# A change to a kernel

A Trainium2 kernel in raw Bass. Each change is traced through the code before it is run; then its result is given, and at the end why.

## The inputs

From the reference program:

~~~python
kernel_name = 'mk_recurrent_d1_jaxref_r8_e1f749'
~~~

The reference program's inputs, by name, type and shape:

~~~text
L0_attn_hidden_states: float32 [4, 256, 512]
L0_attn_in_proj_w: float32 [18560, 512]
L0_attn_conv_w: float32 [10240, 1, 4]
L0_attn_conv_b: float32 [10240]
L0_attn_dt_bias: float32 [128]
L0_attn_D: float32 [128]
L0_attn_norm_w: float32 [8192]
L0_attn_out_proj_w: float32 [512, 8192]
L0_ffn_gate_w: float32 [16, 512]
L0_ffn_u: float32 [896, 512]
L0_ffn_g: float32 [896, 512]
L0_ffn_d: float32 [512, 896]
~~~

## The kernel

This version passes the check below. Parts that the changes do not touch are left out, as marked.

~~~python
from contextlib import ExitStack
import numpy as np
import concourse.bass as bass
from concourse import mybir
ALU = mybir.AluOpType
ACT = mybir.ActivationFunctionType
F32 = mybir.dt.float32
F32R = mybir.dt.float32r
U32 = mybir.dt.uint32
P = 128
T = 1024
H = 512
KT = H // P
NH, HD = 128, 64
G = 8
GH = NH // G
NTT = T // P
NX = 10
NGP = 8
NOP = 8
GROUP_PIECES = NX + NGP + NOP
NE, FI = 16, 56
NF = NE * FI // P
NCP = NX * 5
EPS = 1e-5
STG = 4
WXS = 3
PHASE1 = [[("x", 0, m) for m in range(3, NX)], [("x", 1, m) for m in range(3, NX)]]
GATE_PIECES = [("g", 0, i) for i in range(NGP)]
OUT_PIECES = [("o", 0, i) for i in range(NOP)]
SEQ = []
for _i, _x in enumerate(PHASE1[0]):
    SEQ += [_x, GATE_PIECES[_i]]
SEQ += [GATE_PIECES[7]]
SEQ += OUT_PIECES + [("x", 1, m) for m in range(3)]
SEQ += PHASE1[1]
SEQ += [("x", 2, m) for m in range(3)]
POS = {p: i for i, p in enumerate(SEQ)}
NPIECE = len(SEQ)
assert NPIECE % STG == 0
DTV = 4 + 2 * G
INIT = 12
AHEAD = 3
C_ID, C_TRI, C_NGT, C_A, C_IOTA, C_RC, CW = 0, 128, 512, 640, 768, 784, 784 + 1024
def constants():
    c = np.zeros((P, CW), np.float32)
    i = np.arange(P)
    le = (i[:, None] <= i[None, :]).astype(np.float32)
    c[:, C_ID:C_ID + P] = np.eye(P)
    c[:, C_TRI:C_TRI + 3 * P] = np.concatenate([le, np.ones((P, P)), le], 1)
    c[:, C_NGT:C_NGT + P] = -(i[:, None] > i[None, :]).astype(np.float32)
    c[:, C_A:C_A + NH] = -(np.arange(NH) + 1)
    c[:, C_IOTA:C_IOTA + NE] = np.arange(NE)
    rc = np.zeros((P, 2, 4, P), np.float32)
    for part in range(2):
        for h in range(4):
            rc[2 + 4 * part + h, :, h, :] = -1.0
    c[:, C_RC:C_RC + 1024] = rc.reshape(P, 1024)
    return c
def selector():
    return (np.arange(NE)[:, None] == np.arange(NE * FI)[None, :] // FI).astype(np.float32)
def build(nc, hid, wstream, wdt, cparams, nweight, dtb, dvec, rw, consts, sel, out):
    with ExitStack() as ctx:
        def sb(name, shape, dt=F32):
            return ctx.enter_context(nc.sbuf_tensor(name, shape, dt))
        def psum(name, shape):
            return ctx.enter_context(nc.psum_tensor(name, shape, F32))
        def sem(name):
            return ctx.enter_context(nc.semaphore(name))
        cs_rows = nc.dram_tensor("cs_rows", [2, NTT, NH, P], F32).ap()
        cs_cols = nc.dram_tensor("cs_cols", [4, 2, NH, 3, P], F32).ap()
        dt_scr = nc.dram_tensor("dt_scr", [P, G, 2, P], F32).ap()
        xT_hi = sb("xT_hi", [P, KT, T], F32R)
        xT_lo = sb("xT_lo", [P, KT, T], F32R)
        stg = sb("stg", [P, STG, H])
        wx_hi = sb("wx_hi", [P, WXS, KT, P], F32R)
        wx_lo = sb("wx_lo", [P, WXS, KT, P], F32R)
        wg_hi = sb("wg_hi", [P, 2, KT, H], F32R)
        wg_lo = sb("wg_lo", [P, 2, KT, H], F32R)
        wo_hi = sb("wo_hi", [P, NOP, H], F32R)
        wo_lo = sb("wo_lo", [P, NOP, H], F32R)
        acc = sb("acc", [P, NTT, H])
        xdt = sb("xdt", [P, 4, GH * HD])
        bc = sb("bc", [P, 2, H])
        gm = sb("gm", [P, 2, 3, P])
        decay = sb("decay", [P, 2, 3, 4, P])
        rowt = [sb(f"rowt{i}", [NE, 2, 4, P], F32R) for i in range(2)]
        colt = [sb(f"colt{i}", [10, 3, P], F32R) for i in range(2)]
        conv = sb("conv", [P, 3, H])
        th = sb("th", [P, 2, H])
        xc = sb("xc", [P, 2, H])
        yg = sb("yg", [P, 2, 2, GH * HD])
        yT_hi = sb("yT_hi", [P, NOP, P], F32R)
        yT_lo = sb("yT_lo", [P, NOP, P], F32R)
        cst = sb("cst", [P, C_A])
        dtg = sb("dtg", [P, 2, NTT, GH])
        cpar = sb("cpar", [P, NCP])
        cps = sb("cps", [P, NX, 5])
        nwt = sb("nwt", [P, NOP])
        junk = sb("junk", [P, H], mybir.dt.bfloat16)
        ssq = sb("ssq", [P, 2, 2, 2])
        msq = sb("msq", [P, 2, 2])
        rstd = sb("rstd", [P, 2, 2])
        mhalf = sb("mhalf", [P, NTT])
        st6 = sb("st6", [P, NTT, 6])
        mv2 = sb("mv2", [P, NTT, 2])
        ident_b = sb("ident_b", [P, P], mybir.dt.bfloat16)
        mask_b = sb("mask_b", [P, P], mybir.dt.bfloat16)
        ident = cst[:, C_ID:C_ID + P]
        tri3 = cst[:, C_TRI:C_TRI + 3 * P]
        ngt = cst[:, C_NGT:C_NGT + P]
        pj = [psum(f"pj{i}", [P, H]) for i in range(2)]
        seg = psum("seg", [P, 3, H])
        xbank = [pj[0][:, :], pj[1][:, :], seg[:, 2, :]]
        gbank = [pj[1][:, :], pj[0][:, :]]
        yb = psum("yb", [P, H])
        tb = psum("tb", [P, H])
        ob = psum("ob", [P, H])
        fbank = [[pj[0][:, :], pj[1][:, :]], [seg[:, 0, :], seg[:, 1, :]]]
        tbank = [tb[:, :], yb[:, :], ob[:, :]]
        names = """consts tail pw xn_st xn_v xn_p xn xn_T xT_hi xT_lo wdt_hi wdt_lo pdt dt_raw dt_T z sp_a sp_e sp_l dtv dt_scr cs_p
            cs_hi cs_lo scr init hi lo cpar cps nw dtload pj tap conv tanh silu xt xdt bc_prod gm
            segs exp w y xD u sg yg sq ms rstd yT yhi ylo o acc frl rt_q rt_c rt_p rt_e rt_d rt_x rt_s rt_T
            rt_hi rt_lo selr fp fth fa fhi flo fo fot fr outs xre""".split()
        S = {n: sem("s_" + n) for n in names}
        s_load = [sem(f"s_load{i}") for i in range(STG)]
        s_hid = [sem(f"s_hid{i}") for i in range(NTT)]
        s_rc = [sem(f"s_rc{i}") for i in range(2)]
        def grown(g, half, per, k):
            return g * (2 * per) + (half * per + k)
        def at(g, half, per, k):
            return grown(g, half, per, k) + 1
        def pieces_until(g, p):
            if p[0] == "x" and p[1] == 0 and p[2] < AHEAD:
                return g * NPIECE + (p[2] + 1)
            return g * NPIECE + (AHEAD + POS[p] + 1)
        def piece_source(g, p):
            kind, half, i = p
            if kind == "x":
                return (g + half // 2) * GROUP_PIECES + i
            return g * GROUP_PIECES + (i + (NX if kind == "g" else NX + NGP))
        def piece_dest(p, hi_lo):
            kind, _, i = p
            if kind == "x":
                return (wx_hi, wx_lo)[hi_lo][:, i % WXS].rearrange("p k c -> p (k c)")
            if kind == "g":
                return (wg_hi, wg_lo)[hi_lo][:, i // KT, i % KT, :]
            return (wo_hi, wo_lo)[hi_lo][:, i, :]
        FFN0 = G * GROUP_PIECES
        K0 = AHEAD + G * NPIECE - AHEAD
        FSEQ = [("x", 0, i) for i in range(2 * NF)] + [("o", 0, i) for i in range(NF)] \
            + [("x", 1, i) for i in range(2 * NF)]
        FPOS = {p: i for i, p in enumerate(FSEQ)}
        def f32(ap):
            return ap.bitcast(F32)
        block = ctx.enter_context(nc.Block())
        dA = decay[:, 0].rearrange("p b h l -> p (b h l)")[:, 0:NTT * NH].rearrange("p (t h) -> p t h", t=NTT)
        dtall = xdt[:, 0]
        tmp1 = xdt[:, 1]
# ... lines 160 to 163 left out
        dtb_t = ygf[:, 2560:2560 + NH]
        d_t = gm[:, 0, 0, :]
        extra = ygf[:, 2816:2816 + (C_RC - C_A)]
        rcr = conv[0:10, 0:2].rearrange("p a b -> p (a b)")
# ... lines 168 to 172 left out
        wT_lo = yT_lo[0:NE].rearrange("p a b -> p (a b)")
        selraw = decay[0:NE, 0].rearrange("p b h l -> p (b h l)")[:, 0:NE * FI]
        rw_raw = bc[:, 0, 0:KT * NE]
        rt = gm[:, :, :, :].rearrange("p a b c -> p (a b c)")
# ... lines 177 to 190 left out
        def _(sp):
            for i in range(NTT):
                nc.sync.dma_start(acc[:, i, :], hid[i * P:(i + 1) * P, :]).then_inc(s_hid[i], 16)
                if i == 0:
                    nc.sync.dma_start(cst[:, :], consts[:, 0:C_A]).then_inc(S["consts"], 16)
                    nc.sync.dma_start(wdt_raw, wdt).then_inc(S["pw"], 16)
            nc.sync.dma_start(dtb_t, dtb).then_inc(S["tail"], 16)
            nc.sync.dma_start(d_t, dvec).then_inc(S["tail"], 16)
            nc.sync.dma_start(extra, consts[:, C_A:C_RC]).then_inc(S["tail"], 16)
            nc.sync.dma_start(rcr, consts[0:10, C_RC:CW]).then_inc(S["tail"], 16)
            nc.sync.dma_start(cpar[:, :], cparams[0]).then_inc(S["cpar"], 16)
            for k in range(AHEAD):
# ... lines 203 to 210 left out
            sp.wait_ge(S["scr"], 8 * 16)
            sp.wait_ge(S["init"], INIT)
            def load_piece(g, p):
                k = AHEAD + POS[p]
                sp.wait_ge(S["lo"], g * NPIECE + max(k - STG + 1, 1))
                nc.sync.dma_start(stg[:, k % STG, :],
                                  wstream[bass.ds(piece_source(g, p), 1)].rearrange("o p c -> (o p) c")
                                  ).then_inc(s_load[k % STG], 16)
            def load_exponents(g, half, n):
                b, q = n // 4, n % 4
                bb = 2 * half + b
                sp.wait_ge(S["segs"], at(g, half, 8, max(n - 1, 0)))
                h0 = g * GH + 4 * q
                nc.sync.dma_start(f32(rowt[n % 2][0:2]), cs_rows[:, 2 * bb:2 * bb + 2, bass.ds(h0, 4), :]
                                  ).then_inc(s_rc[n % 2], 16)
                for part in range(2):
                    nc.sync.dma_start(f32(colt[n % 2][2 + 4 * part:6 + 4 * part]),
                                      cs_cols[bb, part, bass.ds(h0, 4), :, :]).then_inc(s_rc[n % 2], 16)
# ... lines 229 to 259 left out
            nc.sync.dma_start(selraw, sel).then_inc(S["frl"], 16)
            nc.sync.dma_start(iota, consts[:, C_IOTA:C_IOTA + NE]).then_inc(S["frl"], 16)
            sp.wait_ge(S["xD"], at(G, 0, 8, 0))
            for i in range(NTT):
# ... lines 264 to 275 left out
        def _(pe):
            for name in "pj xt bc_prod segs y yT o".split():
                nc.tensor.sem_inc(S[name], 1)
            def product(dst, hi_w, lo_w, hi_x, lo_x, first, last):
                nc.tensor.matmul(dst, hi_w, hi_x, start=first, stop=False)
                nc.tensor.matmul(dst, hi_w, lo_x, start=False, stop=False)
                return nc.tensor.matmul(dst, lo_w, hi_x, start=False, stop=last)
            pe.wait_ge(S["consts"], 16)
            for i in range(NTT):
                pe.wait_ge(S["xn"], i + 1)
                if i >= 3:
                    pe.wait_ge(S["xT_lo"], i - 2)
                for k in range(KT):
                    mm = nc.tensor.transpose(tbank[i % 3][:, k * P:(k + 1) * P], acc[:, i, k * P:(k + 1) * P], ident)
                mm.then_inc(S["xn_T"], 1)
            pe.wait_ge(S["wdt_lo"], 1)
# ... lines 292 to 298 left out
            for i in range(2):
                pe.wait_ge(S["dt_raw"], i + 1)
                for t in range(4):
                    mm = nc.tensor.transpose(seg[:, i, t * P:(t + 1) * P], xc[:, i, t * P:(t + 1) * P], ident)
                mm.then_inc(S["dt_T"], 1)
            pe.wait_ge(S["dtv"], 3)
            for i in range(NTT):
                mm = nc.tensor.matmul(seg[:, i // 4, (i % 4) * P:(i % 4 + 1) * P], dA[:, i, :], tri3[:, 0:P],
                                      start=True, stop=True)
                if i % 4 == 3:
                    mm.then_inc(S["cs_p"], 1)
            for b in range(4):
                mm = nc.tensor.matmul(seg[:, 2, b * P:(b + 1) * P], dA[:, 2 * b, :], ngt, start=True, stop=True)
            mm.then_inc(S["cs_p"], 1)
            pe.wait_ge(S["z"], 2)
            pe.wait_ge(S["cs_lo"], 3)
            pe.wait_ge(S["init"], INIT)
            def x_chunk(g, half, m):
                pe.wait_ge(S["lo"], pieces_until(g, ("x", half, m)))
                if m < 2:
                    pe.wait_ge(S["sg"], at(g, half, 8, 0))
                elif m == 2:
                    pe.wait_ge(S["exp"], at(g, half, 8, 0))
                else:
                    pe.wait_ge(S["conv"], at(g, half, 3 * NX, 3 * (m - 2)))
                tok = slice(half * H, (half + 1) * H)
                for k in range(KT):
                    mm = product(xbank[m % 3], wx_hi[:, m % WXS, k, :], wx_lo[:, m % WXS, k, :],
                                 xT_hi[:, k, tok], xT_lo[:, k, tok], k == 0, k == KT - 1)
                mm.then_inc(S["pj"], 1)
            def x_turn(g, half, j):
                pe.wait_ge(S["silu"], at(g, half, NX, j + 3))
                if j == 0:
                    pe.wait_ge(S["u"], at(g, half, 8, 0))
                else:
                    pe.wait_ge(S["xdt"], at(g, half, 8, j))
                for t in range(4):
                    mm = nc.tensor.transpose(yb[:, t * P:(t + 1) * P], xc[:, j % 2, t * P:(t + 1) * P], ident)
                mm.then_inc(S["xt"], 1)
            def bc_products(g, half):
                pe.wait_ge(S["silu"], at(g, half, NX, 2))
                pe.wait_ge(S["exp"], at(g, half, 8, 0))
                for b in range(2):
                    t0 = 2 * b * P
                    nc.tensor.matmul(seg[:, b, 0:2 * P], bc[:, 0, t0:t0 + P], bc[:, 1, t0:t0 + 2 * P],
                                     start=True, stop=True)
                    mm = nc.tensor.matmul(seg[:, b, 2 * P:3 * P], bc[:, 0, t0 + P:t0 + 2 * P],
                                          bc[:, 1, t0 + P:t0 + 2 * P], start=True, stop=True)
                mm.then_inc(S["bc_prod"], 1)
            def exponents(g, half, n):
                if n == 0:
                    pe.wait_ge(S["gm"], at(g, half, 2, 2))
                    pe.wait_ge(S["conv"], at(g, half, 3 * NX, 27))
                pe.wait_ge(S["exp"], at(g, half, 8, n))
                pe.wait_ge(s_rc[n % 2], grown(g, half, 4 * 48, 48 * (n // 2 + 1)))
                for blk in range(3):
                    masked = blk != 1
                    mm = nc.tensor.matmul(seg[:, blk, :], colt[n % 2][:, blk, :],
                                          rowt[n % 2][0:10, min(blk, 1)].rearrange("k h l -> k (h l)"),
                                          start=True, stop=not masked)
                    if masked:
                        mm = nc.tensor.matmul(seg[:, blk, :].rearrange("p (h l) -> p h l", h=4), ident_b[:, :],
                                              mask_b[:, :].unsqueeze(1).to_broadcast([P, 4, P]),
                                              start=False, stop=True)
                mm.then_inc(S["segs"], 1)
            def gate_chunk(g, half, n, ks=range(KT)):
                o, t = (n // 2) % 2, 4 * half + 2 * (n // 4) + n % 2
                if ks[0] == 0:
                    if half == 0 and n in (0, 2):
                        pe.wait_ge(S["lo"], pieces_until(g, ("g", 0, 4 * o + 3)))
                    if n < 2:
                        pe.wait_ge(S["conv"], at(g, half, 3 * NX, 3 * (8, 10)[n]))
                    else:
                        pe.wait_ge(S["sg"], at(g, half, 8, n - 1))
                for k in ks:
                    mm = product(gbank[n % 2], xT_hi[:, k, t * P:(t + 1) * P], xT_lo[:, k, t * P:(t + 1) * P],
                                 wg_hi[:, o, k, :], wg_lo[:, o, k, :], k == 0, k == KT - 1)
                if ks[-1] == KT - 1:
                    mm.then_inc(S["pj"], 1)
            def scan(g, half, n):
                b, q = n // 4, n % 4
                pe.wait_ge(S["w"], at(g, half, 8, n + 1))
                if n == 0:
                    pe.wait_ge(S["xdt"], at(g, half, 8, 8))
                else:
                    pe.wait_ge(S["u"], at(g, half, 8, n))
                for h in range(4):
                    cols = slice((4 * q + h) * HD, (4 * q + h + 1) * HD)
                    o0, o1 = slice(h * HD, (h + 1) * HD), slice(256 + h * HD, 256 + (h + 1) * HD)
                    nc.tensor.matmul(yb[:, o0], decay[:, n % 2, 0, h, :], xdt[:, 2 * b, cols], start=True, stop=True)
                    nc.tensor.matmul(yb[:, o1], decay[:, n % 2, 1, h, :], xdt[:, 2 * b, cols], start=True, stop=False)
                    mm = nc.tensor.matmul(yb[:, o1], decay[:, n % 2, 2, h, :], xdt[:, 2 * b + 1, cols],
                                          start=False, stop=True)
                mm.then_inc(S["y"], 1)
            def y_turn(g, half, b, done, c, r):
                if r == 0 and c == 0:
                    pe.wait_ge(S["yg"], at(g, half, 8, 4 if done else 0))
                pe.wait_ge(S["ylo"], at(g, half, 8, done + 2 * c + r))
                for i in range(4):
                    col = (4 * r + i) * P
                    mm = nc.tensor.transpose(tb[:, i * P:(i + 1) * P], yg[:, b, c, col:col + P], ident)
                mm.then_inc(S["yT"], 1)
            def out_proj(g, half, done, c, ks=range(NOP)):
                if ks[0] == 0:
                    pe.wait_ge(S["ylo"], at(g, half, 8, done + 2 * c + 2))
                    pe.wait_ge(S["acc"], at(g, half, 4, done // 2 + c))
                    if half == 0 and done:
                        pe.wait_ge(S["lo"], pieces_until(g, ("o", 0, 7)))
                for k in ks:
                    mm = product(ob[:, :], yT_hi[:, k, :], yT_lo[:, k, :], wo_hi[:, k, :], wo_lo[:, k, :],
                                 k == 0, k == NOP - 1)
                if ks[-1] == NOP - 1:
                    mm.then_inc(S["o"], 1)
            with nc.tensor.Fori(0, G) as g:
                for half in range(2):
                    for m in range(NX):
# ... lines 415 to 464 left out
            def expert_weights():
                pe.wait_ge(S["rt_s"], 1)
                pe.wait_ge(S["exp"], at(G, 0, 8, 0))
                for i in range(NTT):
                    mm = nc.tensor.transpose(seg[0:NE, i // 4, (i % 4) * P:(i % 4 + 1) * P], wr[:, i, :], ident)
                mm.then_inc(S["rt_T"], 1)
                pe.wait_ge(S["rt_hi"], 2)
                pe.wait_ge(S["rt_lo"], 2)
                pe.wait_ge(S["selr"], 1)
# ... lines 474 to 507 left out
        def _(act):
# ... lines 509 to 529 left out
            for i in range(3):
                act.wait_ge(S["cs_p"], i + 1)
                nc.scalar.activation(cs_hi_t[:, 4 * i:4 * i + 4, :],
                                     seg[:, i, :].rearrange("p (t l) -> p t l", t=4), ACT.Copy
                                     ).then_inc(S["cs_hi"], 1)
            def split_hi(g, p, need_pj=None, need_o=None):
                k = AHEAD + POS[p]
                act.wait_ge(s_load[k % STG], g * (16 * NPIECE // STG) + 16 * (k // STG + 1))
                if need_pj is not None:
                    act.wait_ge(S["pj"], need_pj)
                if need_o is not None:
                    act.wait_ge(S["o"], need_o)
                nc.scalar.activation(piece_dest(p, 0), stg[:, k % STG, :], ACT.Copy).then_inc(S["hi"], 1)
            act.wait_ge(S["dtv"], DTV)
            nc.scalar.dma_start(dt_scr, drg).then_inc(S["dt_scr"], 16)
            act.wait_ge(S["init"], INIT)
            act.wait_ge(S["cs_hi"], 3)
            act.wait_ge(S["scr"], 8 * 16)
            def tap(g, half, m):
                act.wait_ge(S["pj"], at(g, half, 18, m + 1))
                act.wait_ge(S["silu"], at(g, half, NX, max(m - 2, 0)))
                if half == 0 and m == 0:
                    act.wait_ge(S["cps"], g + 1)
                nc.scalar.activation(conv[:, m % 3, :], xbank[m % 3], ACT.Identity,
                                     bias=cps[:, m, 4:5], scale=cps[:, m, 3:4]).then_inc(S["tap"], 1)
            def x_tanh(g, half, m):
                act.wait_ge(S["conv"], at(g, half, 3 * NX, 3 * (m + 1)))
                if m < 2:
                    act.wait_ge(S["yg"], at(g, half, 8, 0))
                else:
                    act.wait_ge(S["silu"], at(g, half, NX, m - 1))
                nc.scalar.activation(th[:, m % 2, :], conv[:, m % 3, :], ACT.Tanh).then_inc(S["tanh"], 1)
            def gate_tanh(g, half, n):
                act.wait_ge(S["pj"], at(g, half, 18, NX + n + 1))
                if n < 2:
                    act.wait_ge(S["silu"], at(g, half, NX, 9 + n))
                else:
                    act.wait_ge(S["yg"], at(g, half, 8, n - 1))
                nc.scalar.activation(th[:, n % 2, :], gbank[n % 2], ACT.Tanh, scale=0.5).then_inc(S["tanh"], 1)
            def decays(g, half, n):
                act.wait_ge(S["segs"], at(g, half, 8, n + 1))
                act.wait_ge(S["y"], at(g, half, 8, max(n - 1, 0)))
                nc.scalar.activation(decay[:, n % 2].rearrange("p b h l -> p (b h l)"),
                                     seg[:, :, :].rearrange("p b c -> p (b c)"), ACT.Exp).then_inc(S["exp"], 1)
            def square(g, half, n):
                b, o, c = n // 4, (n // 2) % 2, n % 2
                act.wait_ge(S["yg"], at(g, half, 8, n + 1))
                act.wait_ge(S["ms"], at(g, half, 4, 2 if b else 0))
                act.wait_ge(S["sq"], at(g, half, 8, n))
                nc.scalar.activation(junk[:, :], yg[:, b, c, o * H:(o + 1) * H], ACT.Square,
                                     accum_out=ssq[:, b, c, o:o + 1]).then_inc(S["sq"], 1)
            def y_hi(g, half, done, c, r):
                act.wait_ge(S["yT"], at(g, half, 8, done + 2 * c + r + 1))
                act.wait_ge(S["o"], at(g, half, 4, done // 2 + c))
                if half == 0 and done == 4:
                    act.wait_ge(S["nw"], 16 * g + 16)
                for i in range(4):
                    k = 4 * r + i
                    ins = nc.scalar.activation(yT_hi[:, k, :], tb[:, i * P:(i + 1) * P], ACT.Copy,
                                               scale=nwt[:, k:k + 1])
                ins.then_inc(S["yhi"], 1)
            with nc.scalar.Fori(0, G) as g:
                for half in range(2):
                    todo = list(SEQ[(0, 26)[half]:(15, 33)[half]])
                    tap(g, half, 0)
                    for m in range(NX):
                        if m < 9:
                            tap(g, half, m + 1)
                        if m in (1, 3):
                            y_hi(g, half, 0, 0, m // 2)
                        if m == 8:
                            y_hi(g, half, 0, 1, 0)
                        for p in todo[:(2, 1)[half]]:
                            if p[0] == "x":
                                split_hi(g, p, need_pj=at(g, half, 18, p[2] - WXS + 1))
                            else:
                                split_hi(g, p, need_pj=at(g, half, 18, 0))
                        todo = todo[(2, 1)[half]:]
                        x_tanh(g, half, m)
                    assert not todo
                    todo = list(SEQ[(15, 33)[half]:(26, 36)[half]])
                    decays(g, half, 0)
                    y_hi(g, half, 0, 1, 1)
                    for n in range(8):
                        if n < 7:
                            decays(g, half, n + 1)
                        gate_tanh(g, half, n)
                        if n >= 4:
                            y_hi(g, half, 4, n // 2 - 2, n % 2)
                        if n >= 2 and n % 2 == 0:
                            square(g, half, n - 2)
                            square(g, half, n - 1)
                        for p in todo[:2 if n else 0]:
                            if p[0] == "o":
                                split_hi(g, p, need_o=at(g, half, 4, 2))
                            else:
                                split_hi(g, p, need_pj=at(g, half, 18, NX))
                        todo = todo[2 if n else 0:]
                    square(g, half, 6)
                    square(g, half, 7)
            act.wait_ge(S["frl"], 48)
            act.wait_ge(S["sg"], at(G, 0, 8, 0))
            nc.scalar.activation(rwh.rearrange("p k e -> p (k e)"), rw_raw, ACT.Copy).then_inc(S["rt_hi"], 1)
            act.wait_ge(S["xt"], at(G, 0, 8, 0))
            for i in range(2):
                act.wait_ge(S["rt_q"], i + 1)
                nc.scalar.activation(xc[0:NE, i, :], seg[0:NE, i, :], ACT.Copy).then_inc(S["rt_c"], 1)
            y_hi(G, 0, 0, 0, 0)
            y_hi(G, 0, 0, 0, 1)
# ... lines 639 to 642 left out
            def ffn_split(kind, half, j):
                k = K0 + FPOS[(kind, half, j)]
                act.wait_ge(s_load[k % STG], 16 * (k // STG + 1))
                if kind == "x" and (half or j >= WXS):
                    prev = 2 * NF * half + j - WXS if j >= WXS else 2 * NF - 1
                    act.wait_ge(S["fp"], 3 * (prev // 2) + prev % 2 + 1)
                nc.scalar.activation(piece_dest((kind, 0, j), 0), stg[:, k % STG, :], ACT.Copy).then_inc(S["hi"], 1)
            act.wait_ge(S["yg"], at(G, 0, 8, 0))
            for half in range(2):
                for f in range(NF):
# ... lines 653 to 657 left out
                    if e == 0:
                        act.wait_ge(S["rt_T"], 1)
                        act.wait_ge(S["o"], at(G, 0, 4, 2))
                        nc.scalar.activation(wT_hi[:, :], seg[0:NE, 0:2, :].rearrange("p b c -> p (b c)"), ACT.Copy
                                             ).then_inc(S["rt_hi"], 1)
                    for j in (2 * f + WXS, 2 * f + WXS + 1):
                        if j < 2 * NF:
                            ffn_split("x", half, j)
# ... lines 666 to 683 left out
        def _(pool):
# ... lines 685 to 692 left out
            def split_lo(k_value, p, k):
                pool.wait_ge(S["hi"], k_value)
                nc.gpsimd.tensor_tensor(piece_dest(p, 1), stg[:, k % STG, :], f32(piece_dest(p, 0)),
                                        ALU.subtract).then_inc(S["lo"], 1)
            nc.gpsimd.memset(f32(wo_hi[:, 1:, :]), 0.0).then_inc(S["init"], 1)
            nc.gpsimd.memset(f32(wo_lo[:, 1:, :]), 0.0).then_inc(S["init"], 1)
            pool.wait_ge(S["xn_T"], NTT)
            nc.gpsimd.memset(acc[:, :, :], 0.0).then_inc(S["init"], 1)
            for k in range(AHEAD):
                split_lo(k + 1, ("x", 0, k), k)
            pool.wait_ge(S["dtv"], 3)
            pool.wait_ge(S["wdt_lo"], 1)
            nc.gpsimd.memset(yg[:, 1, :, :], 0.0).then_inc(S["init"], 1)
            pool.wait_ge(S["init"], INIT)
            def d_term(g, half, b, o):
                pool.wait_ge(S["xdt"], at(g, half, 8, 8))
                pool.wait_ge(S["yT"], at(g, half, 8, 4 if b else 0))
                pool.wait_ge(S["sq"], at(g, half, 8, 0))
                for c in range(2):
                    src = xdt[:, 2 * b + c, o * H:(o + 1) * H].rearrange("p (h d) -> p h d", d=HD)
                    r = dtg[:, 1, 4 * half + 2 * b + c, 8 * o:8 * o + 8].unsqueeze(2).to_broadcast([P, 8, HD])
                    nc.gpsimd.tensor_tensor(yg[:, b, c, o * H:(o + 1) * H].rearrange("p (h d) -> p h d", d=HD),
                                            src, r, ALU.mult).then_inc(S["xD"], 1)
            def inverse_rms(g, half, b):
                first = b == 1
                pool.wait_ge(S["ms"], at(g, half, 4, 2 if first else 4))
                pool.wait_ge(S["acc"], at(g, half, 4, 0))
                nc.gpsimd.tensor_tensor(rstd[:, b, :], msq[:, b, :], mhalf[:, 0:2], ALU.pow
                                        ).then_inc(S["rstd"], 1)
            with nc.gpsimd.Fori(0, G) as g:
                for half in range(2):
                    todo = list(range((0, 26)[half], (15, 33)[half]))
                    for m in range(NX):
                        for i in todo[:(2, 1)[half]]:
                            split_lo(g * NPIECE + (AHEAD + i + 1), SEQ[i], AHEAD + i)
                        todo = todo[(2, 1)[half]:]
                        if m == 2:
                            inverse_rms(g, half, 1)
                    todo = list(range((15, 33)[half], (26, 36)[half]))
                    pool.wait_ge(S["dt_scr"], 16)
                    d_term(g, half, 0, 0)
                    for n in range(8):
# ... lines 735 to 738 left out
                        if n == 4:
                            d_term(g, half, 1, 1)
                        for i in todo[:2 if n else 0]:
                            split_lo(g * NPIECE + (AHEAD + i + 1), SEQ[i], AHEAD + i)
                        todo = todo[2 if n else 0:]
                        if n == 5:
                            inverse_rms(g, half, 0)
# ... lines 746 to 750 left out
        def _(dve):
            for name in "conv silu xdt gm w u sg yg ms ylo acc".split():
                nc.vector.sem_inc(S[name], 1)
            nc.vector.memset(ssq[:, :, :, :], 0.0).then_inc(S["init"], 1)
            nc.vector.memset(nwt[:, :], 1.0).then_inc(S["init"], 1)
            def tile_stats(i):
                dve.wait_ge(s_hid[i], 16)
                nc.vector.bn_stats(st6[:, i, :], acc[:, i, :]).then_inc(S["xn_st"], 1)
                dve.wait_ge(S["xn_st"], 2 * i + 1)
                nc.vector.bn_aggr(mv2[:, i, :], st6[:, i, :]).then_inc(S["xn_st"], 1)
                dve.wait_ge(S["xn_st"], 2 * i + 2)
                nc.vector.tensor_scalar(mv2[:, i, 1:2], mv2[:, i, 1:2], EPS, None, ALU.add).then_inc(S["xn_v"], 1)
            def tile_normalize(i):
                dve.wait_ge(S["xn_p"], i + 2)
                nc.vector.tensor_scalar(acc[:, i, :], acc[:, i, :], mv2[:, i, 0:1], mv2[:, i, 1:2],
                                        ALU.subtract, ALU.mult).then_inc(S["xn"], 1)
            def tile_lo(i):
                dve.wait_ge(S["xT_hi"], i + 1)
                sl = slice(i * P, (i + 1) * P)
                nc.vector.tensor_tensor(xT_lo[:, :, sl], tbank[i % 3].rearrange("p (k t) -> p k t", k=KT),
                                        f32(xT_hi[:, :, sl]), ALU.subtract).then_inc(S["xT_lo"], 1)
            for i in range(NTT + 3):
                if i < NTT:
                    tile_stats(i)
                if 1 <= i <= NTT:
                    tile_normalize(i - 1)
                if i >= 3:
                    tile_lo(i - 3)
            dve.wait_ge(S["wdt_hi"], 1)
            nc.vector.tensor_tensor(wo_lo[:, 0, :], wdt_raw, f32(wo_hi[:, 0, :]), ALU.subtract
                                    ).then_inc(S["wdt_lo"], 1)
            dve.wait_ge(S["consts"], 16)
            nc.vector.tensor_copy(ident_b[:, :], ident).then_inc(S["init"], 1)
            nc.vector.tensor_scalar(mask_b[:, :], tri3[:, 0:P], 1e9, -1e9, ALU.mult, ALU.add).then_inc(S["init"], 1)
            dve.wait_ge(S["tail"], 64)
            for i in range(2):
                nc.vector.tensor_copy(rowt[i][0:10].rearrange("k c h l -> k (c h l)"), rcr).then_inc(S["init"], 1)
                nc.vector.tensor_scalar(colt[i][:, :, :].rearrange("k c l -> k (c l)"), rcr[:, 0:3 * P], 0.0, 1.0,
                                        ALU.mult, ALU.add).then_inc(S["init"], 1)
            for i in range(2):
                dve.wait_ge(S["dt_T"], i + 1)
                nc.vector.tensor_tensor(dtall[:, 512 * i:512 * i + 512].rearrange("p (t h) -> p t h", t=4),
                                        seg[:, i, :].rearrange("p (t h) -> p t h", t=4),
                                        dtb_t.unsqueeze(1).to_broadcast([P, 4, NH]), ALU.add).then_inc(S["z"], 1)
            dve.wait_ge(S["sp_l"], 1)
            dve.wait_ge(S["z"], 2)
            nc.vector.scalar_tensor_tensor(out=tmp2, in0=dtall, scalar=0.0, in1=tmp1, op0=ALU.max, op1=ALU.add
                                           ).then_inc(S["dtv"], 1)
            dve.wait_ge(S["dtv"], 1)
            nc.vector.tensor_scalar(tmp1, tmp2, 0.001, 100.0, ALU.max, ALU.min).then_inc(S["dtv"], 1)
            dve.wait_ge(S["dtv"], 2)
            nc.vector.tensor_tensor(dA, tmp1.rearrange("p (t h) -> p t h", t=NTT),
                                    extra[:, 0:NH].unsqueeze(1).to_broadcast([P, NTT, NH]), ALU.mult
                                    ).then_inc(S["dtv"], 1)
            for i in range(3):
                dve.wait_ge(S["cs_hi"], i + 1)
                nc.vector.tensor_tensor(cs_lo_t[:, 4 * i:4 * i + 4, :], seg[:, i, :].rearrange("p (t l) -> p t l", t=4),
                                        f32(cs_hi_t[:, 4 * i:4 * i + 4, :]), ALU.subtract).then_inc(S["cs_lo"], 1)
            nc.vector.reciprocal(tmp2, tmp1).then_inc(S["dtv"], 1)
            dve.wait_ge(S["dtv"], 4)
            for gi in range(G):
# ... lines 812 to 814 left out
                nc.vector.tensor_tensor(drg[:, gi, 1, :].rearrange("p (t h) -> p t h", t=NTT),
                                        tmp2.rearrange("p (t h) -> p t h", t=NTT)[:, :, hs],
                                        d_t[:, hs].unsqueeze(1).to_broadcast([P, NTT, GH]),
                                        ALU.mult).then_inc(S["dtv"], 1)
            def conv_taps(g, half, m):
                x = xbank[m % 3].rearrange("p (b t) -> p b t", b=2)
                y = conv[:, m % 3, :].rearrange("p (b t) -> p b t", b=2)
                dve.wait_ge(S["tap"], at(g, half, NX, m + 1))
                for s in (1, 2, 3):
                    if s > 1:
                        dve.wait_ge(S["conv"], at(g, half, 3 * NX, 3 * m + s - 1))
                    nc.vector.scalar_tensor_tensor(out=y[:, :, s:], in0=x[:, :, 0:256 - s],
                                                   scalar=cps[:, m, 3 - s:4 - s], in1=y[:, :, s:],
                                                   op0=ALU.mult, op1=ALU.add).then_inc(S["conv"], 1)
            def x_silu(g, half, m):
                dve.wait_ge(S["tanh"], at(g, half, 18, m + 1))
                dve.wait_ge(S["conv"], at(g, half, 3 * NX, 3 * m + 3))
                if m < 2:
                    dst = bc[:, m, :]
                    dve.wait_ge(S["bc_prod"], at(g, half, 1, 0))
                else:
                    dst = xc[:, m % 2, :]
                    dve.wait_ge(S["xt"], at(g, half, 8, max(m - 3, 0)))
                nc.vector.scalar_tensor_tensor(out=dst, in0=th[:, m % 2, :], scalar=1.0, in1=conv[:, m % 3, :],
                                               op0=ALU.add, op1=ALU.mult).then_inc(S["silu"], 1)
            def x_times_dt(g, half, j):
                dve.wait_ge(S["xt"], at(g, half, 8, j + 1))
                if j == 0:
                    if half == 0:
                        dve.wait_ge(S["dtload"], 16 * g + 16)
                    dve.wait_ge(S["y"], at(g, half, 8, 0))
                    dve.wait_ge(S["xD"], at(g, half, 8, 0))
                dt = dtg[:, 0, 4 * half:4 * half + 4, 2 * j:2 * j + 2].unsqueeze(3).to_broadcast([P, 4, 2, HD])
                nc.vector.tensor_tensor(xdt[:, :, j * P:(j + 1) * P].rearrange("p t (h d) -> p t h d", h=2),
                                        yb[:, :].rearrange("p (t h d) -> p t h d", t=4, h=2), dt, ALU.mult
                                        ).then_inc(S["xdt"], 1)
            def mask_products(g, half, b):
                dve.wait_ge(S["bc_prod"], at(g, half, 1, 1))
                dve.wait_ge(S["w"], at(g, half, 8, 0))
                nc.vector.tensor_tensor(gm[:, b].rearrange("p k l -> p (k l)"), seg[:, b, 0:3 * P], tri3, ALU.mult
                                        ).then_inc(S["gm"], 1)
            def block_weights(g, half, n):
                dve.wait_ge(S["exp"], at(g, half, 8, n + 1))
                if n == 0:
                    dve.wait_ge(S["gm"], at(g, half, 2, 2))
                d = decay[:, n % 2]
                nc.vector.tensor_tensor(d, d, gm[:, n // 4].unsqueeze(2).to_broadcast([P, 3, 4, P]), ALU.mult
                                        ).then_inc(S["w"], 1)
            def gate_silu(g, half, n):
                dve.wait_ge(S["tanh"], at(g, half, 18, NX + n + 1))
                nc.vector.scalar_tensor_tensor(out=th[:, n % 2, :], in0=th[:, n % 2, :], scalar=1.0,
                                               in1=gbank[n % 2], op0=ALU.add, op1=ALU.mult
                                               ).then_inc(S["sg"], 1)
            def add_scan(g, half, n):
                b, q = n // 4, n % 4
                dve.wait_ge(S["y"], at(g, half, 8, n + 1))
                dve.wait_ge(S["xD"], at(g, half, 8, 4 * b + 2 * (q // 2) + 2))
                dst = yg[:, b, :, q * 256:(q + 1) * 256]
                nc.vector.tensor_tensor(dst, yb[:, :].rearrange("p (c x) -> p c x", c=2), dst, ALU.add
                                        ).then_inc(S["u"], 1)
            def apply_gate(g, half, n):
                b, o, c = n // 4, (n // 2) % 2, n % 2
                dve.wait_ge(S["u"], at(g, half, 8, (n // 2) * 2 + 2))
                dve.wait_ge(S["sg"], at(g, half, 8, n + 1))
                dst = yg[:, b, c, o * H:(o + 1) * H]
                nc.vector.tensor_tensor(dst, dst, th[:, n % 2, :], ALU.mult).then_inc(S["yg"], 1)
            def mean_square(g, half, b):
                k = 0 if b == 1 else 2
                dve.wait_ge(S["sq"], at(g, half, 8, 0 if b == 1 else 4))
                dve.wait_ge(S["rstd"], at(g, half, 2, 0))
                nc.vector.tensor_tensor(msq[:, b, :], ssq[:, b, :, 0], ssq[:, b, :, 1], ALU.add).then_inc(S["ms"], 1)
                dve.wait_ge(S["ms"], at(g, half, 4, k + 1))
                nc.vector.tensor_scalar(msq[:, b, :], msq[:, b, :], 1.0 / (GH * HD), 4.0 * EPS, ALU.mult, ALU.add
                                        ).then_inc(S["ms"], 1)
            def y_lo(g, half, done, c, r):
                dve.wait_ge(S["yhi"], at(g, half, 8, done + 2 * c + r + 1))
                for i in range(4):
                    k = 4 * r + i
                    ins = nc.vector.scalar_tensor_tensor(out=yT_lo[:, k, :], in0=tb[:, i * P:(i + 1) * P],
                                                         scalar=nwt[:, k:k + 1], in1=f32(yT_hi[:, k, :]),
                                                         op0=ALU.mult, op1=ALU.subtract)
                ins.then_inc(S["ylo"], 1)
            def add_output(g, half, done, c):
                b = 0 if done else 1
                tile = 4 * half + c if done else (6 if half == 0 else 2) + c
                dve.wait_ge(S["o"], at(g, half, 4, done // 2 + c + 1))
                dve.wait_ge(S["rstd"], at(g, half, 2, 2 if done else 1))
                nc.vector.scalar_tensor_tensor(out=acc[:, tile, :], in0=ob[:, :], scalar=rstd[:, b, c:c + 1],
                                               in1=acc[:, tile, :], op0=ALU.mult, op1=ALU.add
                                               ).then_inc(S["acc"], 1)
            with nc.vector.Fori(0, G) as g:
                for half in range(2):
                    if half == 0:
                        dve.wait_ge(S["cpar"], 16 * g + 16)
                        dve.wait_ge(S["tap"], at(g, 0, NX, 0))
                        nc.vector.tensor_scalar(cps[:, :, :].rearrange("p m k -> p (m k)"), cpar[:, :], 0.5, None,
                                                ALU.mult).then_inc(S["cps"], 1)
                        dve.wait_ge(S["cps"], g + 1)
                    for m in range(NX):
# ... lines 914 to 955 left out
            steps = [0]
            def step(ins):
                steps[0] += 1
                ins.then_inc(S["rt_x"], 1)
                dve.wait_ge(S["rt_x"], steps[0])
            dve.wait_ge(S["frl"], 48)
# ... lines 962 to 981 left out
            for i in range(NTT):
                for j, dst in enumerate((wr, wr1)):
                    step(nc.vector.tensor_scalar(dst[:, i, :], iota, ixf[:, i, j:j + 1], w2[:, i, j:j + 1],
                                                 ALU.is_equal, ALU.mult))
            nc.vector.tensor_tensor(wr, wr, wr1, ALU.add).then_inc(S["rt_s"], 1)
            add_output(G, 0, 0, 1)
            dve.wait_ge(S["rt_hi"], 2)
# ... lines 989 to 991 left out
            for half in range(2):
                for f in range(NF):
                    e = half * NF + f
                    dve.wait_ge(S["fth"], e + 1)
                    nc.vector.scalar_tensor_tensor(out=conv[:, 0, :], in0=th[:, 0, :], scalar=1.0, in1=fbank[e % 2][0],
                                                   op0=ALU.add, op1=ALU.mult).then_inc(S["fa"], 1)
                    dve.wait_ge(S["fa"], 3 * e + 1)
                    dve.wait_ge(S["fp"], 3 * e + 3)
                    nc.vector.tensor_tensor(conv[:, 1, :], conv[:, 0, :], fbank[e % 2][1], ALU.mult).then_inc(S["fa"], 1)
                    dve.wait_ge(S["fa"], 3 * e + 2)
                    if e >= 2:
                        dve.wait_ge(S["fhi"], e - 1)
                    nc.vector.scalar_tensor_tensor(out=xc[:, e % 2, :], in0=conv[:, 1, :], scalar=0.5,
                                                   in1=tb[:, :], op0=ALU.mult, op1=ALU.mult).then_inc(S["fa"], 1)
                    dve.wait_ge(S["fhi"], e + 1)
                    nc.vector.tensor_tensor(hT_lo[:, f, :], xc[:, e % 2, :], f32(hT_hi[:, f, :]), ALU.subtract
                                            ).then_inc(S["flo"], 1)
                for t in range(4):
# ... lines 1010 to 1019 left out
                    nc.vector.tensor_tensor(acc[:, i, :], conv[:, 1, :], xdt[:, i // 2, (i % 2) * H:(i % 2 + 1) * H],
                                            ALU.add).then_inc(S["fr"], 1)
def kernel(**inputs):
    import concourse.bacc as bacc
# ... lines 1024 to 1026 left out
    def contraction_tiles(w):
        return w.T.reshape(KT, P, -1).transpose(1, 0, 2).reshape(P, -1)
# ... lines 1029 to 1063 left out
    args = [nc.dram_tensor(k, v.shape, mybir.dt.from_np(v.dtype), kind="ExternalInput").ap()
            for k, v in arrays.items()]
    out = nc.dram_tensor("out", (T, H), F32, kind="ExternalOutput").ap()
# ... lines 1067 to 1070 left out
~~~

## The check

Each version is built for the chip and then run in the instruction-level simulator with its race detector on. The run must end, and the outputs must be finite and agree with the reference within bounds. A version can fail by a data race, a semaphore race, a deadlock, NaN or inf, wrong values, a read of memory that it has not written, or a refusal by the build. The simulator fills memory that was never written with NaN and refuses most reads of bytes that still belong to an earlier tile.

## Change 1, to the kernel above

~~~diff
--- before.py
+++ after.py
@@ -39,7 +39,7 @@
 NPIECE = len(SEQ)
 assert NPIECE % STG == 0
 DTV = 4 + 2 * G
-INIT = 12
+INIT = 10
 AHEAD = 3
 C_ID, C_TRI, C_NGT, C_A, C_IOTA, C_RC, CW = 0, 128, 512, 640, 768, 784, 784 + 1024
 def constants():
@@ -104,8 +104,6 @@
         mhalf = sb("mhalf", [P, NTT])
         st6 = sb("st6", [P, NTT, 6])
         mv2 = sb("mv2", [P, NTT, 2])
-        ident_b = sb("ident_b", [P, P], mybir.dt.bfloat16)
-        mask_b = sb("mask_b", [P, P], mybir.dt.bfloat16)
         ident = cst[:, C_ID:C_ID + P]
         tri3 = cst[:, C_TRI:C_TRI + 3 * P]
         ngt = cst[:, C_NGT:C_NGT + P]
@@ -352,14 +350,9 @@
                 pe.wait_ge(S["exp"], at(g, half, 8, n))
                 pe.wait_ge(s_rc[n % 2], grown(g, half, 4 * 48, 48 * (n // 2 + 1)))
                 for blk in range(3):
-                    masked = blk != 1
                     mm = nc.tensor.matmul(seg[:, blk, :], colt[n % 2][:, blk, :],
                                           rowt[n % 2][0:10, min(blk, 1)].rearrange("k h l -> k (h l)"),
-                                          start=True, stop=not masked)
-                    if masked:
-                        mm = nc.tensor.matmul(seg[:, blk, :].rearrange("p (h l) -> p h l", h=4), ident_b[:, :],
-                                              mask_b[:, :].unsqueeze(1).to_broadcast([P, 4, P]),
-                                              start=False, stop=True)
+                                          start=True, stop=True)
                 mm.then_inc(S["segs"], 1)
             def gate_chunk(g, half, n, ks=range(KT)):
                 o, t = (n // 2) % 2, 4 * half + 2 * (n // 4) + n % 2
@@ -779,9 +772,6 @@
             dve.wait_ge(S["wdt_hi"], 1)
             nc.vector.tensor_tensor(wo_lo[:, 0, :], wdt_raw, f32(wo_hi[:, 0, :]), ALU.subtract
                                     ).then_inc(S["wdt_lo"], 1)
-            dve.wait_ge(S["consts"], 16)
-            nc.vector.tensor_copy(ident_b[:, :], ident).then_inc(S["init"], 1)
-            nc.vector.tensor_scalar(mask_b[:, :], tri3[:, 0:P], 1e9, -1e9, ALU.mult, ALU.add).then_inc(S["init"], 1)
             dve.wait_ge(S["tail"], 64)
             for i in range(2):
                 nc.vector.tensor_copy(rowt[i][0:10].rearrange("k c h l -> k (c h l)"), rcr).then_inc(S["init"], 1)
@@ -857,9 +847,12 @@
                 dve.wait_ge(S["exp"], at(g, half, 8, n + 1))
                 if n == 0:
                     dve.wait_ge(S["gm"], at(g, half, 2, 2))
-                d = decay[:, n % 2]
-                nc.vector.tensor_tensor(d, d, gm[:, n // 4].unsqueeze(2).to_broadcast([P, 3, 4, P]), ALU.mult
-                                        ).then_inc(S["w"], 1)
+                for blk in range(3):
+                    d = decay[:, n % 2, blk]
+                    ins = nc.vector.scalar_tensor_tensor(out=d, in0=d, scalar=1.0,
+                                                         in1=gm[:, n // 4, blk].unsqueeze(1).to_broadcast([P, 4, P]),
+                                                         op0=ALU.min, op1=ALU.mult)
+                ins.then_inc(S["w"], 1)
             def gate_silu(g, half, n):
                 dve.wait_ge(S["tanh"], at(g, half, 18, NX + n + 1))
                 nc.vector.scalar_tensor_tensor(out=th[:, n % 2, :], in0=th[:, n % 2, :], scalar=1.0,
~~~

### Trace

1. The hunks, in the diff's order.
   - `INIT = 12` becomes `INIT = 10`: the threshold on semaphore `init` for SP, PE, ACT and Pool.
   - Two SBUF tensors, `ident_b` and `mask_b`, bf16 `[128,128]`, are dropped (512 bytes per partition fewer).
   - `exponents` on PE: the second matmul into `seg[:, blk, :]` for blk 0 and 2 is gone, and the first has `stop=True` for all three.
   - DVE setup: `dve.wait_ge(S["consts"], 16)` and two instructions that each incremented `init` are gone.
   - `block_weights` on DVE: one `tensor_tensor` over `decay[:, n % 2]` becomes three `scalar_tensor_tensor`, one per blk, with min 1.0 and then multiply. Only the last increments `w`.

2. The `init` count. The printed increments in the old code are: Pool memsets of `wo_hi`, `wo_lo`, `acc`, `yg` (4); DVE `ssq`, `nwt` (2); DVE `ident_b`, `mask_b` (2); DVE `rowt` and `colt` in the loop over `range(2)` (4). The sum is 12, equal to the old constant. Two are removed, leaving 10, equal to the new one. All ten are needed to reach the threshold, so each waiter still waits for every producer. Before its own `wait_ge(S["init"], INIT)` Pool issues all four of its memsets; the last of these waits on `dtv` 3 and `wdt_lo` 1, and the six DVE increments need nothing from Pool's later code. No cycle arises.

3. Does anything still name `ident_b` or `mask_b`? In the printed code their only readers were the removed matmul and their only writers the removed DVE lines. Parts are left out, but the removed names belonged to the mask alone in what is printed.

4. The removed `consts` wait on DVE: does a later DVE read of `cst` become unordered with the DMA? DVE reads `tri3` in `mask_products`, after `dve.wait_ge(S["bc_prod"], at(g, half, 1, 1))`. With g=0, half=0 that value is 0*2+0+1+1 = 2: one from the `sem_inc` at PE's start and one from `bc_products`. PE executes `pe.wait_ge(S["consts"], 16)` before its transposes and therefore before `bc_products`. The chain DMA → consts → PE → bc_prod → DVE orders the read. `extra` and `rcr` come under `tail` 64, which stays. Closed by the `bc_prod` wait.

5. PSUM in `exponents`. Each blk has its own bank of `seg` (512 fp32 = 2 KiB). Previously `start=True` on the first matmul and `start=False` on the second accumulated; now a single matmul with both flags writes 128 × 512. The Trainium skill's PSUM page says such a first matmul clears the bits and overwrites, so nothing old is added. `segs` is on the last of the three; TensorE matmuls complete in program order by the TensorE page, so all three banks are done when `segs` rises. `decays` reads all three after `segs` at n+1. The waits before the writes (`exp` at n, `s_rc`) are untouched. `s_rc[n % 2]` at n=0 is 48, at n=7 is 192, unchanged.

6. Legality of the new DVE operation. `d = decay[:, n % 2, blk]` has shape `[128,4,128]`; `gm[:, n // 4, blk]` is `[128,128]`, `unsqueeze(1)` gives `[128,1,128]`, broadcast to `[128,4,128]`. All fp32, all SBUF, all starting at partition 0, so the same quadrant. An immediate scalar, op0 min, op1 mult: the same instruction as `conv_taps`, and the old multiply broadcast `gm` likewise. `out` equals `in0` exactly, element for element, so no shifted overlap.

7. Only the last of three increments `w`: can PE's `scan` read blk 0 early? The PSUM page says the VectorE queue is strict FIFO, though by the VectorE page a read of an operation's tail by a neighbour needs a semaphore. Here the three touch disjoint blocks, none reads another's output, and completion of the third follows the first two. The reader is PE, behind `w`. `y_lo` prints the same form for four instructions. First trip n=0: `scan` waits `w` at 0*16+0+1+1 = 2, which the third instruction of n=0 brings. n=4 uses gm index 1, slot 0; n=7 gives w = 9. One increment per n stays, so the counts for half 1 and later g hold.

8. Reuse of `decay`. `decays` for n waits `y` at max(n-1, 0), so for n=2 it needs y of n=0, which follows `w` of n=0. The three reads and writes of slot 0 are finished. `gm` is rewritten after `w` at(g, half, 8, 0), which means all eight of the preceding half. Both orders survive.

9. The values without the mask. The mask was `1e9*le - 1e9`: zero for s<=l and -1e9 for s>l, so exp gave 0 above. Now s>l gives cs[l]-cs[s], which is positive since A is negative. With A as far as -128 and dt of order 0.5, 127 steps give roughly 8000; exp in fp32 passes its range near 88. So +inf very probably lands in `decay` for blk 0 and 2, and the question is whether it becomes NaN.

10. `min(inf, 1.0)` is 1.0, and it comes before the multiply. `gm` was built as `seg[:, b, 0:3 * P] * tri3`, with `tri3` = le, ones, le. At s>l `gm` is exactly zero for blk 0 and 2, so the product is 0, the value the mask gave. Inf*0 cannot occur, since op0 runs first. PE reads `decay` only after `w`, and no other printed reader sees the raw exp.

11. Does min disturb valid entries? For s<=l the exponent is a sum of non-positive terms, so exp <= 1 except for rounding at the diagonal; min cuts only a rounding excess. blk 1 spans the two tiles with every exponent non-positive. The exponent's matmul itself is finite, so no inf-inf arises before exp.

12. A remaining question is whether an infinite intermediate alone is rejected. The check as worded requires finite outputs, and the inf lives only between `decays` and `block_weights`; the Trainium skill does not say whether a simulator objects to it.

13. Weighing. Counts, ordering, shapes and PSUM flags hold, and the algebra is preserved. The riskiest access is the read of an overflowed `decay` in `block_weights`; `op0=ALU.min, op1=ALU.mult` with the zeros in `gm` closes it. A pass is forecast, with the chief alternative an objection to inf on the way out of `ACT.Exp`.

Verdict before the run: it passes the check (chance of passing: 66 in 100).

### Result

The version produced NaN or inf.

~~~text
NonfiniteError: dt.float32@seg_set:[[1536, 128], [1, 1536]]_acted has 43557 nonfinite elements, 22.15423583984375%
~~~

## Trying a fix

Step 9 found this overflow, and step 12 its risk: `seg_set` with 128 × 1536 elements is the input of `decays`, and 43557 (22.15 %) leave `ACT.Exp` nonfinite. The cap must precede Exp; ScalarE can supply it alone, without waiting for DVE's partly unprinted order.

~~~diff
--- before.py
+++ after.py
@@ -119,5 +119,5 @@
         names = """consts tail pw xn_st xn_v xn_p xn xn_T xT_hi xT_lo wdt_hi wdt_lo pdt dt_raw dt_T z sp_a sp_e sp_l dtv dt_scr cs_p
             cs_hi cs_lo scr init hi lo cpar cps nw dtload pj tap conv tanh silu xt xdt bc_prod gm
-            segs exp w y xD u sg yg sq ms rstd yT yhi ylo o acc frl rt_q rt_c rt_p rt_e rt_d rt_x rt_s rt_T
+            segs cap exp w y xD u sg yg sq ms rstd yT yhi ylo o acc frl rt_q rt_c rt_p rt_e rt_d rt_x rt_s rt_T
             rt_hi rt_lo selr fp fth fa fhi flo fo fot fr outs xre""".split()
         S = {n: sem("s_" + n) for n in names}
@@ -563,6 +563,9 @@
                 act.wait_ge(S["segs"], at(g, half, 8, n + 1))
                 act.wait_ge(S["y"], at(g, half, 8, max(n - 1, 0)))
-                nc.scalar.activation(decay[:, n % 2].rearrange("p b h l -> p (b h l)"),
-                                     seg[:, :, :].rearrange("p b c -> p (b c)"), ACT.Exp).then_inc(S["exp"], 1)
+                d = decay[:, n % 2].rearrange("p b h l -> p (b h l)")
+                nc.scalar.activation(d, seg[:, :, :].rearrange("p b c -> p (b c)"), ACT.Relu,
+                                     scale=-1.0).then_inc(S["cap"], 1)
+                act.wait_ge(S["cap"], grown(g, half, 8, n + 1))
+                nc.scalar.activation(d, d, ACT.Exp, scale=-1.0).then_inc(S["exp"], 1)
             def square(g, half, n):
                 b, o, c = n // 4, (n // 2) % 2, n % 2
~~~

Relu with scale -1 gives max(-x, 0); Exp with scale -1 then gives exp(min(x, 0)), at most about 1. `cap` starts at 0 and grows by one per n, so the wait is 1 for the first n and 128 for the last. `exp` still follows both readers of `seg`. No other engine is involved, so no cycle is added. The remaining risk is the split DVE multiply, not yet exercised; a pass is likely. Chance of passing: 88 in 100.

The patched version passed the check.

The run confirms that capping before `Exp` cures the fault for the check, and that the split multiply passes; nothing was run on a chip. The mask matmul stays removed, at the price of a second ScalarE instruction for each n, which reads `decay`. `op0=ALU.min` now has at most a rounding excess of `Exp` to cut, since `Exp` gets no positive exponent. The forecast's "both readers of `seg`" is false: in `decays` only `Relu` reads `seg`, and `Exp` reads `decay`.

## Why change 1 failed

The stated check lists NaN or inf as a failure, and the run's message shows that it refuses them in the result of an activation, not only in the kernel's outputs. Before the change the `start=False` matmul with `mask_b` protected `decays`, adding -1e9 where s>l. By the code, `min` turns inf into 1.0 and the zero in `gm` then clears it, so a chip's result would likely be unharmed; that is not run.

On a chip. Only the checker objects to this; by the code and the pages no harm to the result on a chip follows (not run).

The trace in hindsight. Step 12 went wrong. It says "The check as worded requires finite outputs", and so leaves the intermediate inf open. The check also lists "NaN or inf" as a failure in its own right, without limiting it to outputs. Reading that line beside step 9's own "+inf very probably lands in `decay`" would have turned the forecast to a failure by NaN or inf.

Step 13 then let `op0=ALU.min, op1=ALU.mult` close a fault that is met at `ACT.Exp`, before either operation runs.

Step 9's figure of roughly 8000 rests on a dt of order 0.5, which no printed line gives; only the clamp 0.001 to 100 is printed. The overflow that it inferred is the one that the message reports.

Step 6 overstates "the same instruction as `conv_taps`": there the scalar is a `[P, 1]` operand and the operations are mult and add, while an immediate scalar stands in `x_silu`. This did not decide the result.

Steps 2, 5 and 8 hold, and the patched version keeps their counts and waits.

To carry over. When a mask is moved from before an exponential to a clamp after it, check the range of the unmasked exponent: under a check that refuses inf on the way, an exponential that overflows already fails at its own output.
